# A change to a kernel

A Trainium2 kernel in raw Bass. Each change is traced through the code before it is run; then its result is given, and at the end why.

## The inputs

From the reference program:

~~~python
kernel_name = 'mk_seq_postln_d1_jaxref_r8_5413f3'
~~~

The reference program's inputs, by name, type and shape:

~~~text
L0_attn_x: float32 [4, 1024, 256]
L0_attn_Wq: float32 [256, 2048]
L0_attn_bq: float32 [2048]
L0_attn_Wk: float32 [256, 2048]
L0_attn_bk: float32 [2048]
L0_attn_Wv: float32 [256, 2048]
L0_attn_bv: float32 [2048]
L0_attn_Wo: float32 [2048, 256]
L0_attn_bo: float32 [256]
L0_ffn_w_gate: int8 [256, 1024]
L0_ffn_w_up: int8 [256, 1024]
L0_ffn_w_down: int8 [1024, 256]
L0_ffn_s_gate: float32 [1024]
L0_ffn_s_up: float32 [1024]
L0_ffn_s_down: float32 [256]
~~~

## The kernel

This version passes the check below. Parts that the changes do not touch are left out, as marked.

~~~python
import numpy as np
import concourse.bass as bass
from concourse import mybir
F32, F32R, BF16, I8 = mybir.dt.float32, mybir.dt.float32r, mybir.dt.bfloat16, mybir.dt.int8
ACT, ALU, AX = mybir.ActivationFunctionType, mybir.AluOpType, mybir.AxisListType
B, N, DIM = 4, 1024, 256
H, D = 16, 128
P = 128
KT = DIM // P
NT = N // P
GQ = 512
TPG = GQ // P
HEADS = B * H
PAIRS = HEADS // 2
INTER = 1024
JT = INTER // P
FG = B * N // GQ
SCALE = D ** -0.5
EPS = 1e-5
MASKED = -1e38
WQKV = 3 * KT * P
def layer(nc, x_rows, x_cols, w_heads, bias_qk, bias_v, wo_heads, bias_o, wg8, wu8, wd8, s_gate, s_up,
          s_down, rope_cos, rope_sin, ident_in, mask_in, out):
    def sb(name, shape, dt=F32):
        return nc.alloc_sbuf_tensor(name, shape, dt)
    def pb(name, cols):
        return nc.alloc_psum_tensor(name, [P, cols], F32)
    def sem(name):
        return nc.alloc_semaphore(name)
    recip_d = nc.dram_tensor("recip_d", (2, GQ), F32).ap()
    attn_d = nc.dram_tensor("attn_d", (B, P, NT, DIM), F32).ap()
    xT = sb("xT", [P, 2, KT, N], F32R)
    x_raw = sb("x_raw", [P, KT, N])
# ... lines 34 to 36 left out
    W = [sb(f"W{s}", [P, 2, 2, KT, P], F32R) for s in "AB"]
    WV = sb("WV", [P, 2, KT, 2, P], F32R)
    WO = sb("WO", [P, 2, 2, DIM], F32R)
    QK = [sb(f"QK{s}", [P, 2, 2, N], F32R) for s in "AB"]
    V = [sb(f"V{s}", [P, 2, NT, 2 * P], F32R) for s in "AB"]
    OT = [sb(f"OT{s}", [P, 2, N], F32R) for s in "AB"]
    prob_at = [[P * sum(TPG * g + z + 1 for z in range(i)) for i in range(TPG + 1)] for g in range(2)]
    prob = [sb(f"prob{g}", [P, prob_at[g][TPG]]) for g in range(2)]
    PT = sb("PT", [P, 2, 2, GQ], F32R)
# ... lines 46 to 48 left out
    proj = sb("proj", [P, 2, GQ])
    swap = sb("swap", [P, 2, GQ])
    rot = sb("rot", [P, 4, GQ])
    norm_o = sb("norm_o", [P, 2, GQ])
    recip_b = sb("recip_b", [P, 2, GQ])
# ... lines 54 to 73 left out
    S = [pb("S0", N), pb("S1", N)]
    TP = [pb("TP0", GQ), pb("TP1", GQ)]
    O = pb("O", GQ)
    PJ = pb("PJ", GQ)
    v_psum = PJ[:, :].rearrange("p (t c) -> p t c", t=2)
    consts_in, resid_in, consts_ready = (sem(n) for n in ("consts_in", "resid_in", "consts_ready"))
    W_in, x_first, x_in = sem("W_in"), sem("x_first"), sem("x_in")
    WV_in, wv_hi, wv_lo = sem("WV_in"), sem("wv_hi"), sem("wv_lo")
    attn_out, attn_in, late_in = sem("attn_out"), sem("attn_in"), sem("late_in")
    WO_in = sem("WO_in")
    w_hi, w_lo, WO_hi, WO_lo = (sem(n) for n in ("w_hi", "w_lo", "WO_hi", "WO_lo"))
    x_hi, x_lo = sem("x_hi"), sem("x_lo")
    scored, transposed, attended, chunked, v_made, wo_made = (
        sem(n) for n in ("scored", "transposed", "attended", "chunked", "v_made", "wo_made"))
    exped, pt_hi, chunk_sb, rot_hi, v_hi, o_hi = (
        sem(n) for n in ("exped", "pt_hi", "chunk_sb", "rot_hi", "v_hi", "o_hi"))
    maxed, pt_lo, cos_done, rot_done, v_lo, o_norm, recip_ok, added = (
        sem(n) for n in ("maxed", "pt_lo", "cos_done", "rot_done", "v_lo", "o_norm", "recip_ok", "added"))
    bias_at, bias_o_at, o_biased = sem("bias_at"), sem("bias_o_at"), sem("o_biased")
    sin_done, rot_lo, o_lo = (sem(n) for n in ("sin_done", "rot_lo", "o_lo"))
    swapped = [sem("swapped0"), sem("swapped1")]
    recip_out = sem("recip_out")
    recip_in = [sem("recip_in0"), sem("recip_in1")]
    def n_scored(n, s):
        return 8 * n + (s + 1)
    def score_view(a, s):
        if s == TPG:
            return a.rearrange("p (b c) -> p b c", b=2)[:, :, 0:(s + 1) * P // 2]
        return a[:, 0:(s + 1) * P]
    def row_view(a, s):
        return a.rearrange("p (b c) -> p b c", b=2) if s == TPG else a
    def n_step(n, k):
        return 12 * n + (k + 1 - 8)
    def n_four(m, c):
        return 4 * m + (c + 1)
    def n_w(m, q):
        return 2 * m + (q + 1)
    def n_pair(n, par):
        return n + 2 if par == 0 else n + 1
    def n_v(n, par, i):
        return 2 * n_pair(n, par) + (i + 1)
    def n_v_all(head, par):
        return 2 * head + (4 if par == 0 else 2)
    def makes_v(n):
        return not (isinstance(n, int) and n >= HEADS - 2)
    def v_group(n, par, s):
        if isinstance(n, int) and n < 0:
            return s - 4 if s >= 4 else None
        return {4: 2 * par, 6: 2 * par + 1}.get(s) if makes_v(n) else None
    def n_x(b, half):
        return b * 2 + (half + 1)
    def qk_part(w):
        return w[:, 0:2 * KT * P].rearrange("p (q t c) -> p q t c", q=2, t=KT)
    def v_part(w):
        return w[:, :, 2 * KT * P:].rearrange("h p (t c) -> p h t c", t=KT)
    def by_head(part):
        return WV[:, part, :, :, :].rearrange("p t h c -> p h t c")
    def half_resid(b):
        return resid[:, bass.ds((b & 1) * NT, NT), :]
    def halves(a, part, half):
        return (a if part is None else a[:, part])[:, :, half * GQ:(half + 1) * GQ]
    def n_group(n, g):
        return 2 * n + (g + 1)
    def n_made(n, i):
        return 2 * (n - 2) + (i + 1)
    def n_added(n, i):
        return 2 * (n - 2) + (4 + i + 1)
    def wait(e, s, value):
        if not (isinstance(value, int) and value <= 0):
            e.wait_ge(s, value)
    def n_has(n, project):
        return project and not (isinstance(n, int) and n + 2 >= HEADS)
    def w_piece(n, s):
        return s - (4 if isinstance(n, int) and n < 0 else 2)
    def output_of(n, par, s, out_proj):
        if not out_proj:
            return None
        if par == 0:
            slots = {2: 0, 3: 1, 6: 2, 7: 3} if isinstance(n, int) and n == HEADS else {2: 0, 3: 1}
        else:
            slots = {1: 2, 2: 3}
        return (n - par, slots[s]) if s in slots else None
    def output_bank(s):
        return S[(s + 1) % 2][:, GQ:]
    def step(k):
        g, j = (1, k) if k < 8 else (0, k - 8)
        return g, j, max(0, j - TPG * g) * P
    def sequence_timelines(e, run):
        def four(first, next_x=None):
            run(first, 0, 0, True, True, True, True)
            run(first + 1, 1, 0, True, True, True, True)
            run(first + 2, 0, 1, True, True, True, True, next_x)
            run(first + 3, 1, 1, True, True, True, True, next_x)
        run(-1, 1, 1, False, False, True, False)
        run(0, 0, 0, True, False, True, False)
        run(1, 1, 0, True, True, True, False)
        run(2, 0, 1, True, True, True, True)
        run(3, 1, 1, True, True, True, True)
        with e.Fori(1, H // 4 - 1) as it:
            four(it * 4)
        with e.Fori(0, B - 1) as b:
            four(b * H + (H - 4), b + 1)
            with e.Fori(1, H // 4) as it:
                four(b * H + it * 4 + (H - 4))
        run(HEADS - 4, 0, 0, True, True, True, True)
        run(HEADS - 3, 1, 0, True, True, True, True)
        run(HEADS - 2, 0, 1, True, True, True, True)
        run(HEADS - 1, 1, 1, True, True, False, True)
        run(HEADS, 0, 0, False, True, False, True)
    free_v = [V[0][:, a, :, :].rearrange("p t d -> p (t d)") for a in range(2)]
    ffn_w = [xT[:, a, :, :].rearrange("p t n -> p (t n)") for a in range(2)] + [free_v[0]]
    x1T = [t.rearrange("p (a t q) -> p a t q", a=2, t=KT)
           for t in (free_v[1], OT[0][:, :, :].rearrange("p a n -> p (a n)"))]
    fuse = [q[:, :, :, :].rearrange("p a b n -> p (a b n)").rearrange("p (a j q) -> p a j q", a=2, q=GQ)
            for q in QK]
    fuse_f, silu = proj, swap
    down_s = norm_o[:, :, :].rearrange("p b (t c) -> p b t c", c=DIM)
    down_psum = [x[:, :].rearrange("p (t c) -> p t c", c=DIM) for x in (O, PJ)]
    x1 = rot[:, :, 0:DIM]
    w8_in, w_ready, half_in, x1_in = (sem(n) for n in ("w8_in", "w_ready", "half_in", "x1_in"))
    summed, measured, averaged, eps_in, powed = (
        [sem(f"{n}{w}") for w in (1, 2)] for n in ("summed", "measured", "averaged", "eps_in", "powed"))
    x1_done, y_done, out_done = (sem(n) for n in ("x1_done", "y_done", "out_done"))
    normalised = (x1_done, y_done)
    xt_up, xt_hi, xt_lo, gate_up, silued, fused, fuse_hi, fuse_lo, downed, down_read = (
        sem(n) for n in ("xt_up", "xt_hi", "xt_lo", "gate_up", "silued", "fused", "fuse_hi", "fuse_lo", "downed",
                         "down_read"))
    DOWN_AFTER = {0: [-2], 1: [-1], 2: [], 3: [0, 1], 4: [2], 5: [3], 6: [4], 7: [5]}
    late_rows = [p[:, 0:tiles * DIM].rearrange("p (t c) -> p t c", c=DIM) for p, tiles in ((prob[1], 12), (prob[0], 4))]
    def rows(g, t, count=1):
        if g < 2:
            held = resid[:, g * TPG + t:g * TPG + t + count, :]
        elif g < 5:
            held = late_rows[0][:, (g - 2) * TPG + t:(g - 2) * TPG + t + count, :]
        elif g == 5:
            held = late_rows[1][:, t:t + count, :]
        else:
            held = resid[:, (g - 4) * TPG + t:(g - 4) * TPG + t + count, :]
        return held.rearrange("p a c -> p (a c)")
    def groups(run):
        for g in range(FG):
            run(g, g % 2, g == 0, g < FG - 1)
    with nc.Block() as block:
        @block.sync
        def _(sp):
            for half, loaded in ((0, x_first), (1, x_in)):
                sp.dma_start(halves(x_raw, None, half), x_cols[0][:, :, half * GQ:(half + 1) * GQ].rearrange(
                    "t p n -> p t n")).then_inc(loaded, 16)
            for dst, src in ((bqk[:, :, :], bias_qk), (cos_t[:, :], rope_cos), (sin_t[:, :], rope_sin),
                             (ident[:, :], ident_in), (rot[:, 0, 0:P], mask_in), (bv_t[:, :], bias_v),
                             (sg_t[:, 0, :], s_gate), (sg_t[:, 1, :], s_up),
                             (bo_b[:, :], bias_o.to_broadcast([P, DIM])),
                             (sd_b[:, :], s_down.to_broadcast([P, DIM]))):
                sp.dma_start(dst, src).then_inc(consts_in, 16)
            def run(n, par, vb, own, prev, project, out_proj, next_x=None):
                for s in range(8):
                    if project and s < 4:
                        m, c = n + 1, s
                        sp.wait_ge(chunk_sb, n_four(m, c))
                        for lo, hi in ((0, D // 2), (D // 2, 0)):
                            sp.dma_start(swap[lo:lo + D // 2, c % 2, :],
                                         proj[hi:hi + D // 2, c % 2, :]).then_inc(swapped[c % 2], 16)
                    if isinstance(n, int) and n == 0 and s == 6:
                        for b in range(2):
                            sp.dma_start(resid[:, b * NT:(b + 1) * NT, :], x_rows[b]).then_inc(resid_in, 16)
                    if isinstance(n, int) and n == HEADS - 2 and s == 0:
                        sp.wait_ge(x_lo, n_x(B - 1, 1))
                        for i, src in enumerate((wg8, wu8, wd8)):
                            sp.dma_start(w32[:, i, :], src).then_inc(w8_in, 16)
                    if prev and s in (1, 2):
                        reciprocals(n - 1, 1, s == 1)
                    if own and s in (4, 5):
                        reciprocals(n, 0, s == 4)
                    if s == 0 and par == 0 and next_x is not None:
                        sp.wait_ge(x_lo, n_x(next_x - 1, 1))
                        sp.dma_start(x_raw[:, :, :], x_cols[bass.ds(next_x, 1)].rearrange("b t p n -> p (b t) n")
                                     ).then_inc(x_in, 16)
            def reciprocals(n, g, out_part):
                if out_part:
                    sp.wait_ge(recip_ok, n_group(n, g))
                    sp.dma_start(recip_d[g].rearrange("(p t) -> p t", p=P), recip[:, g, :]
                                 ).then_inc(recip_out, 16)
                else:
                    sp.wait_ge(recip_out, 16 * n_group(n, g))
                    sp.dma_start(recip_b[:, g, :], recip_d[g:g + 1, :].to_broadcast([P, GQ])
                                 ).then_inc(recip_in[g], 16)
            sequence_timelines(sp, run)
            sp.wait_ge(transposed, n_step(HEADS, 7))
            sp.dma_start(late_rows[0][:, 0:NT, :], attn_d[1]).then_inc(late_in, 16)
            sp.dma_start(late_rows[0][:, NT:NT + TPG, :], attn_d[2][:, 0:TPG, :]).then_inc(late_in, 16)
            sp.dma_start(late_rows[1], attn_d[2][:, TPG:NT, :]).then_inc(late_in, 16)
            out_v = out.rearrange("(g t p) c -> g p t c", t=TPG, p=P)
            for g in range(FG):
                sp.wait_ge(y_done, 4 * g + 4)
                sp.dma_start(out_v[g], rows(g, 0, TPG).rearrange("p (t c) -> p t c", c=DIM)).then_inc(out_done, 16)
            sp.wait_ge(out_done, 16 * FG)
        @block.gpsimd
        def _(pool):
            def run(n, par, vb, own, prev, project, out_proj, next_x=None):
                m = n + 1
                for s in range(8):
                    if isinstance(n, int) and n == HEADS - 1 and s == 2:
                        inverse_root(0, 0)
                    if prev and par == 0 and s == 0:
                        pool.wait_ge(WO_hi, n >> 1)
                        nc.gpsimd.tensor_tensor(WO[:, :, 1, :], wo_raw[:, :, :], WO[:, :, 0, :].bitcast(F32),
                                                ALU.subtract).then_inc(WO_lo, 1)
                    if prev and s in (1, 7):
                        g = s // 4
                        q, o = (1 - par) , slice(g * GQ, (g + 1) * GQ)
                        pool.wait_ge(o_hi, n_group(n - 1, g))
                        nc.gpsimd.tensor_tensor(norm_o[:, g, :], norm_o[:, g, :],
                                                bias_o_m[:, q:q + 1].to_broadcast([P, GQ]),
                                                ALU.add).then_inc(o_biased, 1)
                        pool.wait_ge(o_biased, n_group(n - 1, g))
                        nc.gpsimd.tensor_tensor(OT[q][:, 1, o], norm_o[:, g, :], OT[q][:, 0, o].bitcast(F32),
                                                ALU.subtract).then_inc(o_lo, 1)
                    if project and 1 <= s < 5:
                        c = s - 1
                        pool.wait_ge(swapped[c % 2], 32 * (2 * m + (c // 2 + 1)))
                        half = slice((c // 2) * GQ, (c // 2 + 1) * GQ)
                        nc.gpsimd.tensor_tensor(swap[:, c % 2, :], swap[:, c % 2, :], sin_t[:, half],
                                                ALU.mult).then_inc(sin_done, 1)
                    if next_x is not None and par == 0 and s in (2, 5):
                        half = s // 4
                        pool.wait_ge(x_hi, n_x(next_x, half))
                        nc.gpsimd.tensor_tensor(halves(xT, 1, half), halves(x_raw, None, half),
                                                halves(xT, 0, half).bitcast(F32), ALU.subtract).then_inc(x_lo, 1)
                    if project and 3 <= s < 7:
                        c = s - 3
                        pool.wait_ge(rot_hi, n_four(m, c))
                        half = slice((c // 2) * GQ, (c // 2 + 1) * GQ)
                        q = QK[1 - par]
                        nc.gpsimd.tensor_tensor(q[:, c % 2, 1, half], rot[:, c, :],
                                                q[:, c % 2, 0, half].bitcast(F32),
                                                ALU.subtract).then_inc(rot_lo, 1)
                    if n_has(n, project) and w_piece(n, s) in range(2):
                        w_low(n + 2, par, w_piece(n, s))
                    if par == 0 and s == 1 and own and makes_v(n):
                        pool.wait_ge(wv_hi, (n >> 1) + 2)
                        nc.gpsimd.tensor_tensor(by_head(1), wv_raw[:, :, :, :], by_head(0).bitcast(F32),
                                                ALU.subtract).then_inc(wv_lo, 1)
            def w_low(m, buf, q):
                pool.wait_ge(w_hi, n_w(m, q))
                nc.gpsimd.tensor_tensor(W[buf][:, q, 1, :, :], w_raw[:, q, :, :],
                                        W[buf][:, q, 0, :, :].bitcast(F32), ALU.subtract).then_inc(w_lo, 1)
            pool.wait_ge(consts_in, 16 * 10)
            pool.wait_ge(w_lo, 2)
            pool.wait_ge(wv_lo, 1)
            pool.wait_ge(x_lo, 2)
            nc.gpsimd.memset(minus_half[:, :], -0.5).then_inc(half_in, 1)
            pool.wait_ge(half_in, 1)
            def inverse_root(w, g):
                pool.wait_ge(eps_in[w], g + 1)
                wait(pool, normalised[w], TPG * g)
                nc.gpsimd.tensor_tensor(rstd[:, w, :], var_eps[:, w, :], minus_half[:, :], ALU.pow
                                        ).then_inc(powed[w], 1)
            sequence_timelines(pool, run)
            def group(g, par, first, more):
                for j in range(JT):
                    pool.wait_ge(fuse_hi, 8 * g + (j + 1))
                    nc.gpsimd.tensor_tensor(fuse[j % 2][:, 1, j // 2, :], fuse_f[:, j % 2, :],
                                            fuse[j % 2][:, 0, j // 2, :].bitcast(F32),
                                            ALU.subtract).then_inc(fuse_lo, 1)
                    if more and j == 1:
                        inverse_root(0, g + 1)
                    if not first and j == 4:
                        inverse_root(1, g - 1)
            groups(group)
            inverse_root(1, FG - 1)
        @block.scalar
        def _(act):
            copy = lambda o, i: nc.scalar.activation(o, i, ACT.Copy)
            act.dma_start(w_raw[:, :, :, :], qk_part(w_heads[0])).then_inc(W_in, 16)
            act.dma_start(wv_raw[:, :, :, :], v_part(w_heads[0:2])).then_inc(WV_in, 16)
            def x_high(b, half):
                if isinstance(b, int) and half == 0:
                    act.wait_ge(x_first, 16)
                else:
                    act.wait_ge(x_in, b * 16 + 16)
                copy(halves(xT, 0, half), halves(x_raw, None, half)).then_inc(x_hi, 1)
            def w_high(m, buf, q):
                act.wait_ge(W_in, 16 * (m + 1))
                copy(W[buf][:, q, 0, :, :].rearrange("p t c -> p (t c)"),
                     w_raw[:, q, :, :].rearrange("p t c -> p (t c)")).then_inc(w_hi, 1)
            def head_column(m):
                return slice(m % H, m % H + 1) if isinstance(m, int) else bass.ds(m & (H - 1), 1)
            def projection_bias(m, buf):
                nc.scalar.copy(bias_m[:, buf, :], bqk[:, :, head_column(m)].rearrange("p b h -> p (b h)")
                               ).then_inc(bias_at, 1)
            def load_w(m):
                act.wait_ge(w_lo, n_w(m - 1, 1))
                src = w_heads[m % H] if isinstance(m, int) else \
                    w_heads[bass.ds(m & (H - 1), 1), :, :].rearrange("b p n -> (b p) n")
                act.dma_start(w_raw[:, :, :, :], qk_part(src)).then_inc(W_in, 16)
            def wv_high(pair):
                act.wait_ge(WV_in, 16 * (pair + 1))
                wait(act, v_made, 4 * pair)
                copy(by_head(0), wv_raw[:, :, :, :]).then_inc(wv_hi, 1)
            def load_wv(n):
                act.wait_ge(wv_lo, (n >> 1) + 2)
                src = w_heads[(n + 4) % H:(n + 4) % H + 2] if isinstance(n, int) else \
                    w_heads.rearrange("(a h) p n -> a h p n", h=2)[bass.ds(((n >> 1) + 2) & (H // 2 - 1), 1)
                                                                   ].rearrange("a h p n -> (a h) p n")
                act.dma_start(wv_raw[:, :, :, :], v_part(src)).then_inc(WV_in, 16)
            w_high(0, 0, 0)
            x_high(0, 0)
            w_high(0, 0, 1)
            wv_high(0)
            x_high(0, 1)
            load_w(1)
            load_wv(-2)
            act.wait_ge(consts_ready, 1)
            projection_bias(0, 0)
            def run(n, par, vb, own, prev, project, out_proj, next_x=None):
                m, nxt = n + 1, 1 - par
                for s in range(8):
                    if s < 4:
                        if own:
                            softmax(n, s)
                        if project:
                            chunk_out(m, nxt, s)
                        if isinstance(n, int) and n == HEADS - 1:
                            ffn_weights(s)
                        if prev:
                            probs_hi(n, 2 * s)
                            probs_hi(n, 2 * s + 1)
                    if next_x is not None and par == 0 and s in (2, 5):
                        act.wait_ge(chunked, n_four(m, s // 4 * 2 + 1))
                        x_high(next_x, s // 4)
                    if s >= 4 and own:
# ... lines 405 to 407 left out
                    i = v_group(n, par, s)
                    if i is not None:
                        act.wait_ge(v_made, n_v(n, par, i))
                        if par == 0:
                            wait(act, attended, n_step(n, 7))
                        copy(V[1 - vb][:, 0, 2 * i:2 * i + 2, :], v_psum).then_inc(v_hi, 1)
                    if isinstance(n, int) and n == HEADS and s == 4:
                        for t in range(TPG):
                            fixed_x1(0, t)
                    if prev and s in (0, 4):
# ... lines 418 to 420 left out
                        act.wait_ge(bias_o_at, n)
                        if not isinstance(n, int) or n > 2:
                            act.wait_ge(added, n_added(n, -1) if par == 0 else n_added(n - 1, 2 * g + 1))
                        nc.scalar.activation(OT[nxt][:, 0, o], norm_o[:, g, :], ACT.Identity,
                                             bias=bias_o_m[:, nxt:nxt + 1]).then_inc(o_hi, 1)
                    if isinstance(n, int) and n == HEADS and s == 5:
                        for t in range(KT):
                            x1T_high(0, 0, t)
                    if project and 3 <= s < 7:
                        c = s - 3
                        half = slice((c // 2) * GQ, (c // 2 + 1) * GQ)
                        act.wait_ge(rot_done, n_four(m, c))
                        copy(QK[nxt][:, c % 2, 0, half], rot[:, c, :]).then_inc(rot_hi, 1)
                    if n_has(n, project) and w_piece(n, s) in range(2):
                        w_high(n + 2, par, w_piece(n, s))
                    if par == 0 and s == 1 and own and makes_v(n):
                        wv_high((n >> 1) + 1)
                    if par == 0 and s == 5 and own and makes_v(n) and n_has(n + 2 if isinstance(n, int) else n, True):
                        load_wv(n)
                    if s == 5 and n_has(n, project):
                        projection_bias(n + 2, par)
                    if s == 5 and own:
                        wait(act, o_lo, n_group(n - 2, 1))
                        nc.scalar.copy(bias_o_m[:, par:par + 1], bv_t[:, head_column(n)]).then_inc(bias_o_at, 1)
                    if w_piece(n, s) == 3 and n_has(n + 1 if isinstance(n, int) else n, project):
                        load_w(n + 3)
                    if next_x is not None and par == 0 and s == 0:
                        act.wait_ge(added, n_added(n - (H - 2), 3))
                        act.dma_start(attn_d[bass.ds((next_x + 2) & 3, 1)].rearrange("b p t c -> (b p) t c"),
                                      half_resid(next_x)).then_inc(attn_out, 16)
                    if next_x is not None and par == 1 and s == 3:
                        act.wait_ge(attn_out, next_x * 16)
                        act.dma_start(half_resid(next_x), x_rows[bass.ds(next_x, 1)].rearrange("b p t c -> (b p) t c")
                                      ).then_inc(resid_in, 16)
                    if isinstance(n, int) and n == HEADS - 2 and s == 0:
                        act.wait_ge(added, n_added(HEADS - H, 3))
                        act.dma_start(attn_d[B - 2], resid[:, 0:NT, :]).then_inc(attn_out, 16)
                    if isinstance(n, int) and n == HEADS - 2 and s == 6:
                        act.wait_ge(attn_out, 16 * B)
                        act.dma_start(resid[:, 0:NT, :], attn_d[0]).then_inc(attn_in, 16)
                    if s == 3 and par == 1 and own:
                        wait(act, WO_lo, (n - 1) >> 1)
                        pair = (n - 1) >> 1
                        src = wo_heads[pair % (H // 2)] if isinstance(n, int) else \
                            wo_heads[bass.ds(pair & (H // 2 - 1), 1), :, :].rearrange("b p n -> (b p) n")
                        act.dma_start(wo_raw[:, :, :], src.rearrange("p (h c) -> p h c", h=2)).then_inc(WO_in, 16)
# ... lines 467 to 470 left out
            def probs_hi(n, k):
                g, j, c0 = step(k)
                act.wait_ge(transposed, n_step(n, k))
                wait(act, attended, n_step(n, k) - 2)
                copy(PT[:, k % 2, 0, c0:], TP[k % 2][:, c0:]).then_inc(pt_hi, 1)
            def softmax(n, s):
                g, i, cols = s // TPG, s % TPG, (s + 1) * P
                act.wait_ge(maxed, n_scored(n, s))
                wait(act, recip_ok, n_group(n - 1, g))
                row = prob[g][:, prob_at[g][i]:prob_at[g][i] + cols]
                nc.scalar.activation(row, row, ACT.Exp, bias=neg_max[:, s:s + 1], scale=-1.0,
                                     accum_out=row_sum[:, s:s + 1]).then_inc(exped, 1)
            def chunk_out(m, m_par, c):
                act.wait_ge(chunked, n_four(m, c))
                act.wait_ge(bias_at, m + 1)
                wait(act, rot_done, n_four(m, c) - 2)
                nc.scalar.activation(proj[:, c % 2, :], S[c % 2][:, GQ:], ACT.Identity,
                                     bias=bias_m[:, m_par, c % 2:c % 2 + 1],
                                     scale=SCALE if c % 2 == 0 else 1.0).then_inc(chunk_sb, 1)
            def ffn_weights(piece):
                i, cols = piece // 2, slice((piece % 2) * INTER, (piece % 2 + 1) * INTER)
                act.wait_ge(w8_in, 48)
                act.wait_ge(chunked, n_four(HEADS - 1, 3))
                copy(ffn_w[i][:, cols], w8[:, i, cols]).then_inc(w_ready, 1)
            def fixed_x1(g, t):
                act.wait_ge(x1_done, TPG * g + (t + 1))
                wait(act, xt_up, 2 * g)
                copy(x1[:, t, :], rows(g, t)).then_inc(x1_in, 1)
            def x1T_high(g, par, t):
                act.wait_ge(xt_up, KT * g + (t + 1))
                copy(x1T[par][:, 0, t, :], TP[t][:, :]).then_inc(xt_hi, 1)
# ... lines 502 to 517 left out
            groups(group)
        @block.vector
        def _(dve):
            sub = lambda o, a, b: nc.vector.tensor_tensor(o, a, b, ALU.subtract)
            dve.wait_ge(w_hi, 1)
            sub(W[0][:, 0, 1, :, :], w_raw[:, 0, :, :], W[0][:, 0, 0, :, :].bitcast(F32)).then_inc(w_lo, 1)
            for half in range(2):
                dve.wait_ge(x_hi, half + 1)
                sub(halves(xT, 1, half), halves(x_raw, None, half), halves(xT, 0, half).bitcast(F32)
                    ).then_inc(x_lo, 1)
                if half == 0:
                    dve.wait_ge(w_hi, 2)
                    sub(W[0][:, 1, 1, :, :], w_raw[:, 1, :, :], W[0][:, 1, 0, :, :].bitcast(F32)).then_inc(w_lo, 1)
                    dve.wait_ge(wv_hi, 1)
                    sub(by_head(1), wv_raw[:, :, :, :], by_head(0).bitcast(F32)).then_inc(wv_lo, 1)
            dve.wait_ge(consts_in, 16 * 10)
            nc.vector.tensor_scalar(bqk[:, 0, :], bqk[:, 0, :], SCALE, None, ALU.mult).then_inc(consts_ready, 1)
            nc.vector.memset(mask_row[:, 0:N - P], 0.0).then_inc(consts_ready, 1)
            nc.vector.tensor_copy(mask_row[:, N - P:], rot[:, 0, 0:P]).then_inc(consts_ready, 1)
            nc.vector.memset(zeros[:, :], 0.0).then_inc(consts_ready, 1)
            dve.wait_ge(consts_ready, 4)
            def run(n, par, vb, own, prev, project, out_proj, next_x=None):
                m, nxt = n + 1, 1 - par
                for s in range(8):
                    if isinstance(n, int) and n == 1 and s == 7:
                        dve.wait_ge(resid_in, 16 * 2)
                        nc.vector.memset(stats[:, 0, 0, :], 0.0).then_inc(added, 4)
                    if isinstance(n, int) and n == HEADS - 1:
                        if s == 0:
                            dve.wait_ge(attn_in, 16)
                            first_sums(0)
                        if s == 1:
                            moments(0, 0)
                        if s == 3:
                            normalise(0, 0)
                        if s == 5:
                            ffn_down_weights()
                    if isinstance(n, int) and n == HEADS and s == 5:
                        x1T_low(0, 0)
                    if own:
                        dve.wait_ge(scored, n_scored(n, s))
                        masked_scores(n, s)
                    if prev and s in (0, 4):
                        g = s // 4
                        dve.wait_ge(attended, n_step(n - 1, 11) if g == 0 else n_step(n, 7))
                        dve.wait_ge(recip_in[g], 16 * n)
                        wait(dve, o_lo, n_group(n - 1, g) - 2)
                        by_tile = lambda x: x.rearrange("d (t p) -> d t p", p=P)
                        nc.vector.tensor_tensor(by_tile(norm_o[:, g, :]), by_tile(O[:, :]),
                                                recip_b[:, g, :].rearrange("d (p t) -> d t p", p=P),
                                                ALU.mult).then_inc(o_norm, 1)
                    if s >= 4 and own:
                        probs_lo(n, s + 4)
                    i = v_group(n, par, s)
                    if i is not None:
                        dve.wait_ge(v_hi, n_v(n, par, i))
                        tiles = slice(2 * i, 2 * i + 2)
                        sub(V[1 - vb][:, 1, tiles, :], v_psum, V[1 - vb][:, 0, tiles, :].bitcast(F32)).then_inc(v_lo, 1)
                    if project and 2 <= s < 6:
                        c = s - 2
                        dve.wait_ge(sin_done, n_four(m, c))
                        dve.wait_ge(cos_done, n_four(m, c))
                        nc.vector.tensor_tensor(rot[:, c, :], rot[:, c, :], swap[:, c % 2, :],
                                                ALU.add).then_inc(rot_done, 1)
                    done = output_of(n, par, s, out_proj)
                    if done:
                        add_output(s, *done)
                    if s < 4 and prev:
                        probs_lo(n, 2 * s)
                    if s < 3 and project:
                        rotate_cos(s, m)
                    if s < 4 and prev:
                        probs_lo(n, 2 * s + 1)
                    if s == 3 and project:
                        rotate_cos(s, m)
                    if own and s == 4:
                        reciprocal(n, 0)
                    if prev and s == 0:
                        reciprocal(n - 1, 1)
            def masked_scores(n, s):
                g, i, cols = s // TPG, s % TPG, (s + 1) * P
                wait(dve, transposed, n_step(n, 7) if g else n_step(n - 1, 11))
                wait(dve, exped, n_scored(n - 1, s))
                dve.nop(nofuse=True)
                nc.vector.tensor_tensor_reduce(row_view(prob[g][:, prob_at[g][i]:prob_at[g][i] + cols], s),
                                               score_view(S[s % 2], s), row_view(mask_row[:, N - cols:], s),
                                               -1.0, -MASKED, ALU.add, ALU.min,
                                               neg_max[:, s:s + 1]).then_inc(maxed, 1)
            def probs_lo(n, k):
                g, j, c0 = step(k)
                dve.wait_ge(pt_hi, n_step(n, k))
                sub(PT[:, k % 2, 1, c0:], TP[k % 2][:, c0:],
                    PT[:, k % 2, 0, c0:].bitcast(F32)).then_inc(pt_lo, 1)
            def add_output(s, n, i):
                dve.wait_ge(wo_made, n_made(n, i))
                dve.wait_ge(added, n_added(n, -1))
                if isinstance(n, int):
                    at = ((n - 2) // H % 2) * NT + 2 * i
                    into = resid[:, at:at + 2, :]
                else:
                    into = resid[:, bass.ds((((n - 2) >> 4) & 1) * NT + 2 * i, 2), :]
                if i == 0:
                    dve.wait_ge(resid_in, (((n - 2) >> 4) + 2) * 16)
                into = into.rearrange("p a c -> p (a c)")
                nc.vector.tensor_tensor(into, into, output_bank(s), ALU.add).then_inc(added, 1)
            def rotate_cos(c, m):
                half = slice((c // 2) * GQ, (c // 2 + 1) * GQ)
                dve.wait_ge(chunk_sb, n_four(m, c))
                wait(dve, rot_lo, n_four(m - 1, c))
                nc.vector.tensor_tensor(rot[:, c, :], proj[:, c % 2, :], cos_t[:, half],
                                        ALU.mult).then_inc(cos_done, 1)
            def reciprocal(n, g):
                dve.wait_ge(exped, n_scored(n, 4 * g + 3))
                wait(dve, recip_out, 16 * (n_group(n, g) - 2))
                nc.vector.reciprocal(recip[:, g, :], row_sum[:, 4 * g:4 * g + 4]).then_inc(recip_ok, 1)
            def ffn_down_weights():
                dve.wait_ge(w8_in, 48)
                dve.wait_ge(attended, n_step(HEADS - 1, 7))
                nc.vector.tensor_copy(ffn_w[2], w8[:, 2, :]).then_inc(w_ready, 1)
            def by_two(x):
                return x.unsqueeze(1).to_broadcast([P, 2, DIM])
            def moments(w, g):
                for t in range(TPG):
                    dve.wait_ge(summed[w], 2 * g + (t // 2 + 1))
                    wait(dve, averaged[w], TPG * g)
                    dve.nop(nofuse=True)
                    nc.vector.bn_stats(stats[:, w, t, :], rows(g, t)).then_inc(measured[w], 1)
                for t in range(TPG):
                    dve.wait_ge(measured[w], TPG * g + (t + 1))
                    wait(dve, normalised[w], TPG * g)
                    dve.nop(nofuse=True)
                    nc.vector.bn_aggr(mv[:, w, t, :], stats[:, w, t, :]).then_inc(averaged[w], 1)
                dve.wait_ge(averaged[w], TPG * g + TPG)
                wait(dve, powed[w], g)
                nc.vector.tensor_scalar(var_eps[:, w, :], mv[:, w, :, 1], EPS, None, ALU.add).then_inc(eps_in[w], 1)
            def normalise(w, g):
                dve.wait_ge(powed[w], g + 1)
                for t in range(TPG):
                    nc.vector.tensor_scalar(rows(g, t), rows(g, t), mv[:, w, t, 0:1], rstd[:, w, t:t + 1],
                                            ALU.subtract, ALU.mult).then_inc(normalised[w], 1)
            def first_sums(g):
                if g == 2:
                    dve.wait_ge(late_in, 48)
                if g == FG - 2:
                    dve.wait_ge(added, n_added(HEADS, 3))
                for pair in range(2):
                    two = rows(g, 2 * pair, 2)
                    nc.vector.tensor_tensor(two.rearrange("p (a c) -> p a c", a=2), two.rearrange(
                        "p (a c) -> p a c", a=2), by_two(bo_b[:, :]), ALU.add).then_inc(summed[0], 1)
            def down_scaled(g):
                for pair in range(2):
                    dve.wait_ge(downed, 8 * g + JT)
                    dve.wait_ge(summed[1], 2 * g)
                    nc.vector.tensor_tensor(down_s[:, pair, :, :], down_psum[pair], by_two(sd_b[:, :]),
                                            ALU.mult).then_inc(down_read, 1)
            def second_sums(g):
                for pair in range(2):
                    two = rows(g, 2 * pair, 2)
                    dve.wait_ge(down_read, 2 * g + (pair + 1))
                    dve.wait_ge(x1_done, TPG * g + TPG)
                    nc.vector.tensor_tensor(two, two, down_s[:, pair, :, :].rearrange("p t c -> p (t c)"),
                                            ALU.add).then_inc(summed[1], 1)
            def x1T_low(g, par):
                for t in range(KT):
                    dve.wait_ge(xt_hi, KT * g + (t + 1))
                    sub(x1T[par][:, 1, t, :], TP[t][:, :], x1T[par][:, 0, t, :].bitcast(F32)).then_inc(xt_lo, 1)
            sequence_timelines(dve, run)
            def group(g, par, first, more):
                for j in range(JT):
# ... lines 687 to 690 left out
                    wait(dve, fuse_lo, 8 * g + (j - 1))
                    nc.vector.scalar_tensor_tensor(fuse_f[:, j % 2, :], S[j % 2][:, GQ:], sg_t[:, 1, j:j + 1],
                                                   silu[:, j % 2, :], ALU.mult, ALU.mult).then_inc(fused, 1)
                    if more and j == 0:
# ... lines 695 to 713 left out
        def _(pe):
            mm = nc.tensor.matmul
            def run(n, par, vb, own, prev, project, out_proj, next_x=None):
                m, nxt = n + 1, 1 - par
                def scores(s):
                    q, k = QK[par][:, 0], QK[par][:, 1]
                    pe.wait_ge(rot_lo, n_four(n, 1 if s < 4 else 3))
                    wait(pe, maxed, n_scored(n, s) - 2)
                    if s >= 4:
                        wait(pe, chunk_sb, n_four(m, s % 2 + 2) if project else 0)
                    output_read(s)
                    cols = (s + 1) * P
# ... lines 726 to 733 left out
                def transposes(k):
                    g, j, c0 = step(k)
                    pe.wait_ge(exped, n_scored(n, 3) if g == 0 else n_scored(n - 1, 7))
                    wait(pe, pt_lo, n_step(n, k) - 2)
                    for i in range(c0 // P, TPG):
                        last = nc.tensor.transpose(TP[k % 2][:, i * P:(i + 1) * P],
                                                   prob[g][:, prob_at[g][i] + j * P:prob_at[g][i] + (j + 1) * P],
                                                   ident[:, :])
                    last.then_inc(transposed, 1)
# ... lines 743 to 755 left out
                def chunk(c):
                    half = slice((c // 2) * GQ, (c // 2 + 1) * GQ)
                    if c < 2:
                        pe.wait_ge(w_lo, n_w(m, c))
# ... lines 760 to 762 left out
                    if c >= 2:
                        pe.wait_ge(chunk_sb, n_four(m, c) - 2)
                    output_read(c)
                    for i, (pw, px) in enumerate(((0, 0), (0, 1), (1, 0))):
                        for t in range(KT):
                            last = mm(S[c % 2][:, GQ:], W[nxt][:, c % 2, pw, t, :], xT[:, px, t, half],
                                      start=i == 0 and t == 0, stop=i == 2 and t == KT - 1)
                    last.then_inc(chunked, 1)
# ... lines 771 to 783 left out
                def output_read(s):
                    before = output_of(n, par, s - 1, out_proj)
                    if before:
                        pe.wait_ge(added, n_added(*before))
                def output(s, nn, i):
                    if i == 0:
                        pe.wait_ge(WO_lo, nn >> 1)
                    pe.wait_ge(o_lo, n_group(nn - 1, i // 2))
                    if project:
                        pe.wait_ge(chunk_sb, n_four(m, s - 1))
                    pe.wait_ge(added, n_added(nn, i - 1))
                    for tile in range(2):
# ... lines 796 to 801 left out
                for s in range(8):
                    if own:
                        scores(s)
                    if s < 4 and project:
                        chunk(s)
                    made = output_of(n, par, s, out_proj)
# ... lines 808 to 814 left out
                    elif prev and s < 4:
# ... lines 816 to 818 left out
                        transposes(2 * s + 1)
                    if isinstance(n, int) and n == HEADS and s == 5:
                        x1_transposes(0)
                    i = v_group(n, par, s)
                    if s == 4 and i is not None:
                        values(i)
                    if s == 4 and prev:
                        attend(n, 6, nxt, before)
                        attend(n, 7, nxt, before)
                    if s >= 4 and own:
                        transposes(s + 4)
                    if s > 4 and i is not None:
                        values(i)
                    if s > 4 and own:
                        attend(n, s + 3, par, vb)
            def x1_transposes(g):
                pe.wait_ge(x1_in, g * TPG + TPG)
                wait(pe, xt_lo, 2 * g)
                for t in range(KT):
                    for i in range(TPG):
                        last = nc.tensor.transpose(TP[t][:, i * P:(i + 1) * P], x1[:, i, t * P:(t + 1) * P],
                                                   ident[:, :])
                    last.then_inc(xt_up, 1)
# ... lines 842 to 844 left out
            def down(g, j):
                pe.wait_ge(fuse_lo, 8 * g + (j + 1))
                if j == 0:
                    wait(pe, down_read, 2 * g)
                    for bank in (O, PJ):
                        mm(bank[:, :], zeros[:, 0:P], zeros[:, :], start=True, stop=False)
                for i in range(TPG):
                    for part in range(2):
                        last = mm(down_psum[i // 2][:, i % 2, :], fuse[j % 2][:, part, j // 2, i * P:(i + 1) * P],
                                  ffn_w[2].rearrange("p (j c) -> p j c", j=JT)[:, j, :],
                                  start=False, stop=j == JT - 1 and part == 1 and i % 2 == 1)
                last.then_inc(downed, 1)
# ... lines 857 to 879 left out
def rope_tables():
    inv = (1.0 / 10000.0 ** (np.arange(0, D, 2, dtype=np.float32) / np.float32(D))).astype(np.float32)
    f = (np.arange(N, dtype=np.float32)[:, None] * inv[None, :]).astype(np.float32)
    f = np.concatenate([f, f], axis=1).T.astype(np.float64)
    sign = np.where(np.arange(D) < D // 2, -1.0, 1.0)[:, None]
    return np.cos(f).astype(np.float32), (sign * np.sin(f)).astype(np.float32)
def kernel(**inputs):
    import concourse.bacc as _bacc
    from concourse.bass_utils import run_bass_kernel_spmd as _run
    a = {k.split("_", 1)[1]: np.asarray(v) for k, v in inputs.items()}
    x = a["attn_x"]
    cos, sin = rope_tables()
    def heads(w):
        return w.reshape(KT, P, H, P).transpose(2, 1, 0, 3)
    def words(w):
        return np.ascontiguousarray(w.transpose(1, 0, 2)).reshape(P, -1).view(np.int32)
# ... lines 896 to 917 left out
    for name, v in arrays.items():
        v = np.ascontiguousarray(v)
        feed[f"in_{name}"] = v
        args[name] = nc.dram_tensor(f"in_{name}", v.shape, mybir.dt.from_np(v.dtype), kind="ExternalInput").ap()
    args["out"] = nc.dram_tensor("out", (B * N, DIM), F32, kind="ExternalOutput").ap()
# ... lines 923 to 926 left out
~~~

## The check

Each version is built for the chip and then run in the instruction-level simulator with its race detector on. The run must end, and the outputs must be finite and agree with the reference within bounds. A version can fail by a data race, a semaphore race, a deadlock, NaN or inf, wrong values, a read of memory that it has not written, or a refusal by the build. The simulator fills memory that was never written with NaN and refuses most reads of bytes that still belong to an earlier tile.

## Change 1, to the kernel above

~~~diff
--- before.py
+++ after.py
@@ -119,7 +119,7 @@
     def v_group(n, par, s):
         if isinstance(n, int) and n < 0:
             return s - 4 if s >= 4 else None
-        return {4: 2 * par, 6: 2 * par + 1}.get(s) if makes_v(n) else None
+        return {5: 2 * par, 7: 2 * par + 1}.get(s) if makes_v(n) else None
     def n_x(b, half):
         return b * 2 + (half + 1)
     def qk_part(w):
@@ -169,11 +169,11 @@
         run(1, 1, 0, True, True, True, False)
         run(2, 0, 1, True, True, True, True)
         run(3, 1, 1, True, True, True, True)
-        with e.Fori(1, H // 4 - 1) as it:
+        for it in range(1, H // 4 - 1):
             four(it * 4)
-        with e.Fori(0, B - 1) as b:
+        for b in range(0, B - 1):
             four(b * H + (H - 4), b + 1)
-            with e.Fori(1, H // 4) as it:
+            for it in range(1, H // 4):
                 four(b * H + it * 4 + (H - 4))
         run(HEADS - 4, 0, 0, True, True, True, True)
         run(HEADS - 3, 1, 0, True, True, True, True)
@@ -294,6 +294,10 @@
                         half = slice((c // 2) * GQ, (c // 2 + 1) * GQ)
                         nc.gpsimd.tensor_tensor(swap[:, c % 2, :], swap[:, c % 2, :], sin_t[:, half],
                                                 ALU.mult).then_inc(sin_done, 1)
+                        pool.wait_ge(sin_done, n_four(m, c))
+                        pool.wait_ge(cos_done, n_four(m, c))
+                        nc.gpsimd.tensor_tensor(rot[:, c, :], rot[:, c, :], swap[:, c % 2, :],
+                                                ALU.add).then_inc(rot_done, 1)
                     if next_x is not None and par == 0 and s in (2, 5):
                         half = s // 4
                         pool.wait_ge(x_hi, n_x(next_x, half))
@@ -347,7 +351,7 @@
             act.dma_start(w_raw[:, :, :, :], qk_part(w_heads[0])).then_inc(W_in, 16)
             act.dma_start(wv_raw[:, :, :, :], v_part(w_heads[0:2])).then_inc(WV_in, 16)
             def x_high(b, half):
-                if isinstance(b, int) and half == 0:
+                if isinstance(b, int) and b == 0 and half == 0:
                     act.wait_ge(x_first, 16)
                 else:
                     act.wait_ge(x_in, b * 16 + 16)
@@ -573,12 +577,6 @@
                         dve.wait_ge(v_hi, n_v(n, par, i))
                         tiles = slice(2 * i, 2 * i + 2)
                         sub(V[1 - vb][:, 1, tiles, :], v_psum, V[1 - vb][:, 0, tiles, :].bitcast(F32)).then_inc(v_lo, 1)
-                    if project and 2 <= s < 6:
-                        c = s - 2
-                        dve.wait_ge(sin_done, n_four(m, c))
-                        dve.wait_ge(cos_done, n_four(m, c))
-                        nc.vector.tensor_tensor(rot[:, c, :], rot[:, c, :], swap[:, c % 2, :],
-                                                ALU.add).then_inc(rot_done, 1)
                     done = output_of(n, par, s, out_proj)
                     if done:
                         add_output(s, *done)
~~~

### Trace

1. The diff, hunk by hunk.
- `v_group`: the V slots move from s = 4, 6 to s = 5, 7 for n ≥ 0. It touches PJ (`v_psum`), `V`, `v_made`, `v_hi`, `v_lo`.
- `sequence_timelines`: the `e.Fori` loops become Python loops, so n, b and `next_x` become ints on every engine.
- Pool: after the sin product, two waits and `rot += swap` with `rot_done`.
- `x_high`: the `x_first` branch now also asks `b == 0`.
- Vector: the `rot += swap` block and its waits on `sin_done` and `cos_done` go.

2. V slots, counts. `n_v(n, par, i)` gives, for n=0, par 0: 2·2+i+1 = 5, 6; for n=1, par 1: 2·2+i+1 with i=2,3 = 7, 8. Run −1 keeps s = 4..7 and counts 1..4. Order and totals are unchanged. The last makers are n=60, 61, since `makes_v` is false from 62. The consumer total `n_v_all(n, 0)` = 2n+4 is reached at s=7 of run n−1, and `attend(n, 8)` comes at s=5 of run n.

3. V slots, Tensor order. Could a value group be dropped or issued twice? At s=5 and 7 the branch `if s > 4 and i is not None: values(i)` issues each once, after `transposes(s + 4)`. Scalar at s=5 waits `v_made`, and for par 0 `attended` at `n_step(n, 7)` = 12n. Those attends, k=6 and 7, are issued at s=4, ahead of `values`. `transposes(9)` needs `pt_lo` for k=7, which Vector produces at s=3. No cycle arises. The waits inside `values` and `attend` are left out; the printed counters keep their order.

4. V slots, reuse of xT and WV. In run 14, Scalar overwrites half 1 of xT at s=5. The last old reader is `values(3)` of run 13, now at s=7. Scalar first waits `chunked` for chunk 3 of run 14, later on Tensor. The Trainium skill's tensor-engine page says matmuls start and complete in program order, so that wait covers the reader. For WV, `wv_high` in run n waits `v_made` at 4·pair = 2n+4, exactly reached by run n−1 at s=7. The new x half 0 is split at s=2 of run 14, before its new slot at s=5.

5. Unrolling, coverage. First loop: it=1,2 gives n=4..11. b=0: 12..15, with `next_x`=1 for 14 and 15, then 16..27; b=1: 28..31, 32..43; b=2: 44..47, 48..59. The tail starts at 60. Every head occurs once, with the same `par` and `vb`.

6. Unrolling, int branches. Does any `isinstance` test change meaning for n=4..59?
- `n_has` needs n+2 ≥ 64, `makes_v` n ≥ 62, `load_w` n+3 ≥ 64: none applies.
- The n = 0, 1, 62, 63, 64 specials stay in the tail or head.
- `load_wv` takes heads (n+4)%16 and the next; the dynamic form took pair ((n>>1)+2)&7, the same two heads for even n.
- `add_output`: `(n-2)//H % 2` equals `((n-2)>>4)&1`.
- `head_column` and the `wo_heads` index agree likewise.
- Scalar's `n > 2` condition on the `added` wait holds from n=4.
- `wait` skips only values ≤ 0; `n_scored(n-1, s)` at n=4 is 25 or more.
- `act.wait_ge(added, n_added(14-14, 3))` is −4+8 = 4, a positive value.
Left-out lines may contain further tests, which cannot be examined. `bass.ds(next_x, 1)` now gets 1, 2, 3 and `(next_x+2)&3` gets 3, 0, 1; all are in range for B=4, and a literal start is ordinary for a slice helper.

7. `x_high`. With ints, b=1 half 0 would have met the old `x_first` branch and its value 16, long satisfied. Now `isinstance(b, int) and b == 0 and half == 0` sends b=1 to `x_in` ≥ 32. `x_in` holds 16 from the first half-load and gains 16 from the `next_x`=1 load, so 32 means that load landed. b=2, 3 ask 48 and 64. This closes the hazard that unrolling opens.

8. Moved add, data. Operands `rot` and `swap` are fp32 SBUF [128, 512], legal for Pool. Do the sin product and the add need a wait on the same engine? The GPSIMD page of the Trainium skill says consecutive Pool instructions are no barrier between cores; `pool.wait_ge(sin_done, n_four(m, c))` stands between them. `cos_done` at 4m+c+1 covers Vector's write of `rot[:, c]`. The later Pool subtract waits `rot_hi`, which follows `rot_done`.

9. Moved add, deadlock. Pool at s=c+1 now needs cosine c, issued by Vector at s=c.
- c=0: Vector's s=0 needs old `o_lo`, `attended`, `recip_in`, `pt_hi`, and `rot_lo` of the previous projection, which Pool has issued by s=3..6 of the previous run.
- c=2: `rotate_cos(2)` needs `chunk_sb` for c=2; `chunk_out` needs `rot_done` for c=0, Pool s=1. Vector's `add_output` at s=2 for par 0 needs `o_lo` group 0, which Pool produces at s=1 before its rotation.
- c=3: Vector s=3 needs `chunk_sb` for c=3, hence `rot_done` for c=1, Pool s=2. Pool at s=3 waits `rot_hi` for c=0, which Scalar gives at s=3 after `chunk_out(3)` and the probabilities, none needing Pool s=4.
Run −1 has no softmax and follows the same chain.

10. Removed Vector waits. Did other Vector work lean on `sin_done`? `rotate_cos` rewrites `rot` after its own `rot_lo` wait, and `norm_o` after `o_lo`. `proj` is rewritten by Scalar after `rot_done`, which still implies both `cos_done` and, through `swapped` and `sin_done`, the end of the DMA reads. `swap` is rewritten by the DMA after `chunk_sb`, itself after `rot_done` of c−2. In the FFN, Vector writes `fuse_f` = `proj`; it has passed `scored` for head 63, whose Tensor wait on `rot_lo` follows the final rotation. `rot_done` has one incrementing engine, in order.

11. Weighing. The riskiest new access is Pool's read of `rot` and `swap`, closed by the waits on `cos_done` and `sin_done`; next is the batch reload under unrolled ints, closed by `b == 0`. No fault is found. What remains is the left-out lines and literal starts in `bass.ds`. The forecast is a pass.

Verdict before the run: it passes the check (chance of passing: 85 in 100).

### Result

The version passed the check. It also gave the right result on a Trainium2 chip.

## Why change 1 passed

A near version failed with a data race:

~~~text
RaceCondition: Single-core race (core 0)
READ(x_raw) without proper synchronization with prior op WRITE(x_raw) that updates x_in to 32, but this READ only waited on x_in >= 16. The prior op is SDMA packets on HWDGE queue of SP (qSPDynamicHW) engines 0,1,2,3,4,5,6,7,8,9,10,11,12,13,14,15 (#190 on engine 0).
Prior Instruction I-358 :  SP DMACopy wait:S[x_lo]>=2 out=[dt.float32@x_raw_set:[[2048, 128], [1024, 2], [1, 1024]]] in=[dt.float32@in_x_cols_set+262144:[[1024, 128], [131072, 2], [1, 1024]]] queue=qSPDynamicHW mode=Copy oob_is_err=True cce_op=AluOpType.bypass single_packet=False ant_dge_precooked=True  update:S[x_in]+=16
[cut]
~~~

From that version to this one:

~~~diff
--- before.py
+++ after.py
@@ -352,5 +352,5 @@
             act.dma_start(wv_raw[:, :, :, :], v_part(w_heads[0:2])).then_inc(WV_in, 16)
             def x_high(b, half):
-                if isinstance(b, int) and half == 0:
+                if isinstance(b, int) and b == 0 and half == 0:
                     act.wait_ge(x_first, 16)
                 else:
~~~

The riskiest place is the reload of `x_raw` for a new batch. Once `e.Fori` becomes `range`, `next_x` is an int, so the old test `isinstance(b, int) and half == 0` would also be true for batch 1 and choose `act.wait_ge(x_first, 16)`. Only the first half-load ever increments `x_first`, so that wait is already met. The added `b == 0` sends batches 1, 2 and 3 to `act.wait_ge(x_in, b * 16 + 16)`, that is 32, 48 and 64; batch 0's second half-load brings `x_in` to 16 and each reload adds 16.

The near version lacks only that test. Its message names I-358, the SP copy into `x_raw` that takes `x_in` to 32, and a read that had waited only on `x_in >= 16`. The message does not name the reader; it is likely Scalar's copy in `x_high(1, 0)`, whose last `x_in` wait was the 16 of `x_high(0, 1)`. The deciding rule is in the code: the wait must name the increment of that load or imply it. The Trainium skill's DMA page agrees that data has landed only at the full count.

The moved `rot` add is held by `pool.wait_ge(sin_done, n_four(m, c))` and `pool.wait_ge(cos_done, n_four(m, c))`.

The trace in hindsight. The forecast was right. Step 7 decided it: it saw that unrolling would route batch 1 to `x_first`, and that `b == 0` asks for 32 instead; the near version's race is that fault. Step 4 is false in "The last old reader is `values(3)` of run 13": run 14 projects head 15 of the old batch, and its chunks 2 and 3 read half 1 of `xT`, so chunk 3 of run 14 is the last. The wait on `chunked` for chunk 3 covers it all the same. Step 7 is false in "`x_in` holds 16 from the first half-load": that load increments `x_first`, and the load of half 1 brings `x_in` to 16; the 32 it asks for batch 1 still stands. Steps 3 and 6 left waits inside `values` and `attend`, and possible int tests, to left-out lines. The pass settles, for this version, the literal starts in `bass.ds`.

To carry over. When a runtime loop is unrolled in Python, check each `isinstance(..., int)` branch for values that now enter it, and check that the wait it picks counts the load that fills the buffer about to be read.
